# A change to a kernel

A Trainium2 kernel in Tile for eight cores. Each change is traced through the code before it is run; then its result is given, and at the end why.

## The inputs

From the reference program:

~~~python
kernel_name = 'mk_macaron_d1_jaxref_r8_922ee9'
~~~

The reference program's inputs, by name, type and shape, before any split over the cores:

~~~text
L0_attn_x: bfloat16 [8, 512, 128]
L0_attn_w1_w: bfloat16 [128, 128]
L0_attn_w1_b: bfloat16 [128]
L0_attn_v1_w: bfloat16 [128, 128]
L0_attn_v1_b: bfloat16 [128]
L0_attn_w2_w: bfloat16 [128, 128]
L0_attn_w2_b: bfloat16 [128]
L0_attn_conv_w: bfloat16 [128, 1, 3]
L0_attn_A: bfloat16 [128, 16]
L0_attn_B_ssm: bfloat16 [128, 16]
L0_attn_C_ssm: bfloat16 [128, 16]
L0_attn_D_ssm: bfloat16 [128]
L0_ffn_Wr: bfloat16 [8, 128]
L0_ffn_br: bfloat16 [8]
L0_ffn_W1: bfloat16 [8, 512, 128]
L0_ffn_b1: bfloat16 [8, 512]
L0_ffn_W2: bfloat16 [8, 128, 512]
L0_ffn_b2: bfloat16 [8, 128]
L0_ffn_ln_w: bfloat16 [128]
L0_ffn_ln_b: bfloat16 [128]
~~~

## The kernel

This version passes the check below.

~~~python
from contextlib import ExitStack
from concourse import bass, mybir
from concourse.masks import make_identity
ALL = ("core_a", "core_b", "hbm")
AF = mybir.ActivationFunctionType
OP = mybir.AluOpType
AX = mybir.AxisListType
BF = mybir.dt.bfloat16
F32 = mybir.dt.float32
NS = 16
PIECES = [(0, 126), (126, 254), (254, 382), (382, 512)]
DEPTH = 4
def input_shard_spec():
    return {"L0_attn_x": (ALL, None, None), "L0_ffn_W1": (ALL, None, None), "L0_ffn_W2": (ALL, None, None), "L0_ffn_b1": (ALL, None)}
def kernel(tc, ins, outs):
    nc = tc.nc
    V, S, G, T = nc.vector, nc.scalar, nc.gpsimd, nc.tensor
    I = {k[3:]: v for k, v in ins.items()}
    out = outs[0]
    ctx = ExitStack()
    ctx.enter_context(tc.block(name="main", schedule_with_timeline_sim=True))
    by_hand = ExitStack()
    ET = mybir.EngineType
    pool_by_hand = ExitStack()
    pool_by_hand.enter_context(tc.manual_schedule(engines={ET.Pool}))
    by_hand.enter_context(tc.manual_schedule(engines={ET.PE, ET.Activation, ET.DVE, ET.SP}))
    cp = ctx.enter_context(tc.tile_pool(name="const", bufs=1))
    wp = ctx.enter_context(tc.tile_pool(name="work", bufs=3))
    hp = ctx.enter_context(tc.tile_pool(name="hbuf", bufs=DEPTH + 3))
    pools = {tag: ctx.enter_context(tc.tile_pool(name="ps_" + tag, bufs=n, space=bass.MemoryType.PSUM)) for tag, n in (("h", 2), ("y", 2), ("u", 2), ("g", 1), ("v", 1))}
    def psm(shape, dt, tag="g"):
        return pools[tag].tile(shape, dt, name="pm_" + tag, tag="pm_" + tag)
    def const(name, shape, dt=BF):
        return cp.tile(shape, dt, name=name)
    x_bf = const("x_bf", [128, 4, 128])
    w1n = const("w1n", [128, 4, 128])
    w2n = const("w2n", [128, 512])
    b1n = const("b1n", [128, 4])
    wrn = const("wrn", [8, 128])
    wrm = const("wrm", [8, 128])
    b2 = const("b2", [8, 128])
    lnw, lnb = const("lnw", [128, 128]), const("lnb", [128, 128])
    sw1, sv1, sw2 = (const(n, [128, 128]) for n in ("sw1", "sv1", "sw2"))
    sw1m, sv1m = const("sw1m", [128, 128]), const("sv1m", [128, 128])
    kc = const("kc", [128, 3])
    abc = const("abc", [128, 3, NS])
    dss = const("dss", [128, 1])
    w2b = const("w2b", [128, 128])
    sy, sc = nc.sync, nc.scalar
    V.memset(w2b[:], 0.0)
    xs = I["attn_x"][:].rearrange("b (t p) d -> p (b t) d", p=128)
    sc.dma_start(out=w1n[:].rearrange("p j h -> p (j h)"), in_=I["ffn_W1"][:].rearrange("e (p j) h -> p (e j h)", j=4))
    sy.dma_start(out=b1n[:], in_=I["ffn_b1"][:].rearrange("e (p j) -> p (e j)", j=4))
    sc.dma_start(out=x_bf[:, 0, :], in_=xs[:, 0, :])
    sy.dma_start(out=w2n[:], in_=I["ffn_W2"][:].rearrange("e h f -> (e h) f"))
    sc.dma_start(out=wrn[:], in_=I["ffn_Wr"][:])
    sy.dma_start(out=x_bf[:, 1:4, :], in_=xs[:, 1:4, :])
    sc.dma_start(out=wrm[:, 127:128], in_=I["ffn_br"][:].unsqueeze(1))
    sy.dma_start(out=b2[:], in_=I["ffn_b2"][:])
    for i, k in enumerate("ABC"):
        sy.dma_start(out=abc[:, i, :], in_=I["attn_A" if k == "A" else f"attn_{k}_ssm"][:])
    sy.dma_start(out=dss[:], in_=I["attn_D_ssm"][:].unsqueeze(1))
    sy.dma_start(out=kc[:], in_=I["attn_conv_w"][:].rearrange("c o k -> c (o k)"))
    sy.dma_start(out=sw1[:], in_=I["attn_w1_w"][:])
    sy.dma_start(out=sw1m[:, 127:128], in_=I["attn_w1_b"][:].unsqueeze(1))
    sy.dma_start(out=sv1[:], in_=I["attn_v1_w"][:])
    sy.dma_start(out=sv1m[:, 127:128], in_=I["attn_v1_b"][:].unsqueeze(1))
    sy.dma_start(out=sw2[:], in_=I["attn_w2_w"][:])
    sy.dma_start(out=w2b[0:1, :], in_=I["attn_w2_b"][:].unsqueeze(0))
    sy.dma_start(out=lnw[:], in_=I["ffn_ln_w"][:].partition_broadcast(128))
    sy.dma_start(out=lnb[:], in_=I["ffn_ln_b"][:].partition_broadcast(128))
    b2h = const("b2h", [128, 128])
    cwp = [const(f"cwp{i}", [128, 128]) for i in range(4)]
    warm = const("warm", [128, 512])
    V.memset(warm[:], 0.0)
    for t in cwp:
        V.memset(t[:], 0.0)
    mhalf = const("mhalf", [128, 3, 1], F32)
    G.memset(mhalf[:], -0.5)
    xnb = [const(f"xnb{i}", [128, 4, 128]) for i in range(3)]
    for t in xnb:
        G.memset(t[:, :, 127:128], 1.0)
    ident = const("ident", [128, 128])
    make_identity(nc, ident[:])
    xn2T = const("xn2T", [128, 514])
    xnT = [const("xn1T", [128, 512]), xn2T[:, 1:513], const("xn3T", [128, 512])]
    res = const("res", [128, 128])
    G.memset(res[:, 127:128], -1.0)
    G.tensor_copy(out=res[:, 0:127], in_=ident[:, 0:127])
    G.affine_select(out=res[:], in_=res[:], compare_op=OP.is_ge, fill=0.0, base=126, pattern=[[0, 128]], channel_multiplier=-1)
    ones1 = const("ones1", [128, 128])
    G.memset(b2h[:], 0.0)
    def late_constants():
        G.memset(ones1[:], 0.0)
        G.memset(ones1[0:1, :], 1.0)
        G.memset(xn2T[:, 0:1], 0.0)
        G.memset(xn2T[:, 513:514], 0.0)
        G.memset(hs[0][:, :, 0:1], 0.0)
    def fold(eng, dst, src):
        shape = list(dst.shape[:-1]) + [127]
        eng.tensor_sub(out=dst[..., 0:127], in0=src[..., 0:127], in1=src[..., 127:128].to_broadcast(shape))
    w1m = const("w1m", [128, 4, 128])
    w1o = const("w1o", [128, 512])
    w2o = const("w2o", [128, 512])
    w1T = const("w1T", [128, 8, 4, 128])
    w2T = const("w2T", [128, 8, 4, 128])
    wrT = const("wrT", [128, 8])
    def prep_router():
        fold(V, wrm[:], wrn[:])
        p = psm([128, 8], BF)[:]
        T.transpose(p, wrm[:], ident[0:8, 0:8])
        V.tensor_scalar_mul(out=wrT[:], in0=p, scalar1=0.5)
    def prep_expert():
        V.tensor_copy(out=w1m[:, :, 127], in_=b1n[:])
        fold(V, w1m[:, 0:2], w1n[:, 0:2])
        fold(G, w1m[:, 2:4], w1n[:, 2:4])
        p = [psm([128, 256], BF, "u")[:] for _ in range(2)]
        q = psm([128, 512], BF, "y")[:]
        for j in range(4):
            T.transpose(p[j // 2][:, j % 2 * 128:][:, 0:128], w1m[:, j, :], ident[:])
        for j in range(4):
            T.transpose(q[:, j * 128:(j + 1) * 128], w2n[:, j::4], ident[:])
        yield
        for i in range(2):
            h = slice(i * 256, i * 256 + 256)
            V.tensor_copy(out=w1o[:, h], in_=p[i])
            send_weights(i, w1T[:, :, 2 * i:2 * i + 2], w1o[:, h])
        S.mul(w2o[:], q, -0.5)
        send_weights(2, w2T[:], w2o[:])
        yield
    def send_weights(i, dst, src):
        cc.remote_dma_broadcast_einops(dst.rearrange("p e j f -> p e (j f)"), src, remote_sem=cc.sems[i], repeat="R p f -> S p R f")
        cc.wait_inc(cc.sems[i], 16, acquire=[dst], expected_ns=(3500, 5000, 8000)[i])
    held = set()
    def hold(tag="g"):
        while tag in held:
            yield
        held.add(tag)
    def stats(srcs, eps, nm, eng=G):
        n = len(srcs)
        st = wp.tile([128, 3, 6], F32, name="st_" + nm, tag="st_" + nm)
        mv = wp.tile([128, 3, 2], F32, name="mv_" + nm, tag="mv_" + nm)
        rs = wp.tile([128, 3, 1], F32, name="rs_" + nm, tag="rs_" + nm)
        for i, src in enumerate(srcs):
            V.bn_stats(out=st[:, i, :], in_=src)
        for i in range(n):
            V.bn_aggr(out=mv[:, i, :], in_=st[:, i, :])
        eng.tensor_scalar_add(out=mv[:, 0:n, 1:2], in0=mv[:, 0:n, 1:2], scalar1=eps)
        G.tensor_tensor(out=rs[:, 0:n, :], in0=mv[:, 0:n, 1:2], in1=mhalf[:, 0:n, :], op=OP.pow)
        return [(mv[:, i, 0:1], rs[:, i, :]) for i in range(n)]
    def shifted(mean, rs):
        nb = wp.tile([128, 1], F32, name="nb")
        G.tensor_scalar(out=nb[:], in0=mean, scalar1=rs, scalar2=-1.0, op0=OP.mult, op1=OP.mult)
        return nb[:]
    def norm(src, t, k, st=None, tag="g", by_act=False):
        if st is None:
            ((mean, rs),) = stats([src[:, t, :]], 1e-5, "a")
            yield
        else:
            mean, rs = st
        if by_act:
            S.activation(out=xnb[k][:, t, 0:127], in_=src[:, t, 0:127], func=AF.Identity, bias=shifted(mean, rs), scale=rs)
        else:
            V.tensor_scalar(out=xnb[k][:, t, 0:127], in0=src[:, t, 0:127], scalar1=mean, scalar2=rs, op0=OP.subtract, op1=OP.mult)
        yield
        yield from hold(tag)
        pt = psm([128, 128], BF, tag)[:]
        T.transpose(pt, xnb[k][:, t, :], ident[:])
        yield
        S.copy(out=xnT[k][:, t * 128:(t + 1) * 128], in_=pt)
        held.discard(tag)
        yield
    ga = {}
    def gates(t, k, tag="g"):
        XT = xnT[k][:, t * 128:(t + 1) * 128]
        yield from hold(tag)
        lp = psm([128, 8], F32, tag)[:]
        T.matmul(lp, XT, wrT[:], start=True, stop=True)
        yield
        mx = wp.tile([128, 8], F32, name="mx")
        V.max(out=mx[:], in_=lp)
        ms = wp.tile([128, 1], F32, name="ms")
        V.tensor_add(out=ms[:], in0=mx[:, 0:1], in1=mx[:, 1:2])
        mk = wp.tile([128, 8], F32, name="mk")
        V.tensor_tensor(out=mk[:], in0=lp, in1=mx[:, 1:2].to_broadcast([128, 8]), op=OP.is_ge)
        yield
        th = wp.tile([128, 8], F32, name="th")
        S.activation(out=th[:], in_=lp, func=AF.Tanh, bias=ms[:], scale=-2.0)
        held.discard(tag)
        yield
        cw = wp.tile([128, 8], F32, name="cw", bufs=6)
        V.scalar_tensor_tensor(out=cw[:], in0=th[:], scalar=-1.0, in1=mk[:], op0=OP.add, op1=OP.mult)
        cwb = cwp[t]
        V.tensor_copy(out=cwb[:, 0:8], in_=cw[:])
        yield
        yield from hold(tag)
        pc = psm([128, 128], BF, tag)[:]
        T.transpose(pc, cwb[:], ident[:])
        yield
        cwT = wp.tile([128, 128], BF, name="cwT", bufs=6)
        S.copy(out=cwT[:], in_=pc)
        held.discard(tag)
        ga[k, t] = cw, cwT
        yield
    def pre(src, t, k, st=None, tag="g"):
        yield from norm(src, t, k, st, tag)
        yield from gates(t, k, tag)
    def post(src, t, k, dst, by_pool=False):
        acc = accs.pop((k, t))
        ((mean, rs),) = stats([acc], 1e-12, "z", V if k == 2 and t == 3 else G)
        xb = wp.tile([128, 128], F32, name="xb")
        G.tensor_add(out=xb[:], in0=lb2[:], in1=src[:, t, :])
        z = wp.tile([128, 128], F32, name="z")
        if by_pool:
            yield
            S.activation(out=z[:], in_=acc, func=AF.Identity, bias=shifted(mean, rs), scale=rs)
            G.tensor_mul(out=z[:], in0=z[:], in1=lw2[:])
            G.tensor_add(out=dst, in0=z[:], in1=xb[:])
            yield
            return
        V.scalar_tensor_tensor(out=z[:], in0=acc, scalar=mean, in1=lw2[:], op0=OP.subtract, op1=OP.mult)
        yield
        V.scalar_tensor_tensor(out=dst, in0=z[:], scalar=rs, in1=xb[:], op0=OP.mult, op1=OP.add)
        yield
    hT, accs = {}, {}
    def up(k, e, t):
        h = psm([128, 4, 128], F32, "h")
        for j in range(4):
            T.matmul(h[:, j, :], w1T[:, e, j, :], xnT[k][:, t * 128:(t + 1) * 128], start=True, stop=True)
        hT[k, e, t] = hp.tile([128, 4, 128], BF, name="hT", tag="hT")
        S.activation(out=hT[k, e, t][:], in_=h[:], func=AF.Gelu)
    yq, sums = [], []
    def down(k, e, t):
        cw, cwT = ga[k, t]
        hh = hT.pop((k, e, t))
        cut = [0, 4, 6, 8] if (k, t) == (2, 3) else [0, 4, 8]
        if e in cut:
            yq[:] = [e, psm([128, 4, 128], F32, "y")]
        e0, y = yq
        for j in range(4):
            T.matmul(y[:, e - e0, :], hh[:, j, :], w2T[:, e, j, :], start=(j == 0), stop=(j == 3))
        if e + 1 not in cut:
            return
        n = e + 1 - e0
        ys = wp.tile([128, 4, 128], BF, name="ys", bufs=4)
        m = 2 if k == 0 and t == 3 else n
        V.tensor_tensor(out=ys[:, 0:m], in0=y[:, 0:m], in1=cw[:, e0:e0 + m].unsqueeze(2).to_broadcast([128, m, 128]), op=OP.mult)
        for i in range(m, n):
            S.mul(ys[:, i, :], y[:, i, :], cw[:, e0 + i:e0 + i + 1])
        terms = [ys[:, i, :] for i in range(n)]
        if e == 3 or k == 2 and t < 3:
            eng = G if e == 3 else V
            sm = wp.tile([128, 2, 128], BF, name="sm", bufs=4)
            eng.tensor_add(out=sm[:], in0=ys[:, 0:2, :], in1=ys[:, 2:4, :])
            terms = [sm[:, i, :] for i in range(2)]
            if k == 2 and e == 3:
                s1 = wp.tile([128, 128], BF, name="s1", bufs=3)
                G.tensor_add(out=s1[:], in0=sm[:, 0, :], in1=sm[:, 1, :])
                terms = [s1[:]]
        if e == 3:
            sums.clear()
        sums.extend(terms)
        if e == 7:
            acc = psm([128, 128], F32, "y")
            accs[k, t] = acc[:]
            T.matmul(acc[:], xnT[k][:, t * 128:(t + 1) * 128], res[:], start=True, stop=False)
            T.matmul(acc[:], cwT[:], b2h[:], start=False, stop=False)
            for i, x in enumerate(sums):
                T.matmul(acc[:], ident[:], x, start=False, stop=(i == len(sums) - 1))
    wkT = const("wkT", [128, 5, 128])
    dg = const("dg", [128, 3 * NS + 2, 128])
    aa = const("aa", [128, 2, NS], F32)
    co = const("co", [128, 3 * NS + 2], F32)
    bo = const("bo", [128, 2, NS], F32)
    bx = const("bx", [128, 1], F32)
    def diags(d0, d1):
        n = d1 - d0
        G.affine_select(out=dg[:, d0:d1, :], in_=co[:, d0:d1].unsqueeze(2).to_broadcast([128, n, 128]), compare_op=OP.is_equal, fill=0.0, base=0, pattern=[[0, n], [-1, 128]], channel_multiplier=1)
    def prep_ssm():
        pw = lambda i: co[:, i * NS:(i + 1) * NS]
        kcf = const("kcf", [128, 3], F32)
        S.activation(out=pw(0), in_=abc[:, 0, :], func=AF.Tanh, scale=0.5)
        V.scalar_tensor_tensor(out=pw(2), in0=abc[:, 1, :], scalar=0.5, in1=abc[:, 2, :], op0=OP.mult, op1=OP.mult)
        V.tensor_scalar_mul(out=co[:, 49:50], in0=dss[:], scalar1=0.5)
        diags(32, 48)
        V.tensor_scalar(out=pw(0), in0=pw(0), scalar1=0.5, scalar2=0.5, op0=OP.mult, op1=OP.add)
        V.tensor_reduce(out=co[:, 48:49], in_=pw(2), axis=AX.X, op=OP.add)
        diags(0, 16)
        yield
        V.tensor_copy(out=aa[:, 0, :], in_=pw(0))
        V.tensor_mul(out=aa[:, 1, :], in0=pw(0), in1=pw(0))
        V.tensor_mul(out=pw(1), in0=pw(2), in1=pw(0))
        V.tensor_copy(out=bo[:, 0, :], in_=pw(1))
        V.tensor_mul(out=bo[:, 1, :], in0=pw(1), in1=pw(0))
        V.tensor_reduce(out=bx[:], in_=pw(1), axis=AX.X, op=OP.add)
        V.tensor_add(out=co[:, 48:49], in0=co[:, 48:49], in1=co[:, 49:50])
        yield
        diags(48, 50)
        diags(16, 32)
        late_constants()
        yield
        fold(G, sw1m[:], sw1[:])
        fold(G, sv1m[:], sv1[:])
        V.tensor_copy(out=kcf[:], in_=kc[:])
        yield
        yield
        wk = wp.tile([128, 3, 128], BF, name="wk", tag="wk", bufs=1)
        for i in range(3):
            V.tensor_scalar_mul(out=wk[:, i, :], in0=sw1m[:], scalar1=kcf[:, i:i + 1])
        yield
        p = psm([128, 5, 128], BF, "u")
        for i in range(3):
            T.transpose(p[:, i, :], wk[:, i, :], ident[:])
        T.transpose(p[:, 3, :], sv1m[:], ident[:])
        T.transpose(p[:, 4, :], sw2[:], ident[:])
        yield
        V.tensor_copy(out=wkT[:, 0:4, :], in_=p[:, 0:4, :])
        V.tensor_scalar_mul(out=wkT[:, 4, :], in0=p[:, 4, :], scalar1=0.5)
        yield
    DG = lambda i, s: dg[:, i * NS + s, :]
    xc = [const(f"xc{i}", [128, 2, (b - a) // 2]) for i, (a, b) in enumerate(PIECES)]
    hs = [const(f"hs{i}", [128, NS, (b - a) // 2 + 1]) for i, (a, b) in enumerate(PIECES)]
    vg = const("vg", [128, 512])
    gt = const("gt", [128, 512])
    rb, ready = [], set()
    def ssm(i):
        t0, t1 = PIECES[i]
        n, nk = t1 - t0, (t1 - t0) // 2
        H, X = hs[i], xc[i]
        uv = psm([128, 2, 256], F32, "u")
        u, v = uv[:, 0, 0:n], uv[:, 1, 0:n]
        for j in (2, 1, 0):
            T.matmul(u, wkT[:, j, :], xn2T[:, t0 + j:t1 + j], start=(j == 2), stop=(j == 0))
        T.matmul(v, wkT[:, 3, :], xn2T[:, t0 + 1:t1 + 1], start=True, stop=True)
        tu, tv = (wp.tile([128, 130], F32, name=nm, bufs=2) for nm in ("tu", "tv"))
        S.activation(out=tu[:, :n], in_=u, func=AF.Tanh, scale=0.5)
        S.activation(out=tv[:, :n], in_=v, func=AF.Tanh, scale=0.5)
        yield
        V.scalar_tensor_tensor(out=X[:].rearrange("p i k -> p k i"), in0=tu[:, :n].rearrange("p (k i) -> p k i", i=2), scalar=1.0, in1=u.rearrange("p (k i) -> p k i", i=2), op0=OP.add, op1=OP.mult)
        vs = wp.tile([128, 130], F32, name="vs", bufs=2)
        S.copy(out=vs[:, :n], in_=v)
        G.tensor_mul(out=tv[:, :n], in0=tv[:, :n], in1=vs[:, :n])
        G.tensor_add(out=vg[:, t0:t1], in0=tv[:, :n], in1=vs[:, :n])
        yield
        if i:
            r = rb.pop()
            V.scalar_tensor_tensor(out=r[:, 1:2], in0=X[:, 0, 0:1], scalar=bx[:], in1=r[:, 1:2], op0=OP.mult, op1=OP.add)
            V.scalar_tensor_tensor(out=r[:], in0=X[:, :, 0], scalar=co[:, 48:49], in1=r[:], op0=OP.mult, op1=OP.add)
            V.tensor_mul(out=gt[:, t0:t0 + 2], in0=r[:], in1=vg[:, t0:t0 + 2])
            ready.add(i - 1)
            yield
        yp = vb[:, t0:t1].rearrange("p (i k) -> p i k", i=2)
        acc = dict(start=False, skip_group_check=True)
        T.matmul(yp[:, 0, :], dg[:, 48, :], X[:, 0, :], stop=False, **acc)
        T.matmul(yp[:, 1, :], dg[:, 49, :], X[:, 1, :], stop=False, **acc)
        s0 = 0
        for m in (6, 5, 5):
            grp = range(s0, s0 + m)
            c = 1 if i else 0
            w = psm([128, m, nk + c], F32, "u")
            T.matmul(w[:, :, c:], ident[:], X[:, 1:2, :].to_broadcast([128, m, nk]), start=True, stop=False, skip_group_check=True)
            for j, s in enumerate(grp):
                T.matmul(w[:, j, c:], DG(0, s), X[:, 0, :], stop=True, **acc)
            if i:
                T.matmul(w[:, :, 0:1], ident[:], hs[i - 1][:, s0:s0 + m, -1:], stop=True, **acc)
            for j, s in enumerate(grp):
                with tc.high_priority(offset=-60):
                  V.tensor_tensor_scan(out=H[:, s, 1 - c:], data0=aa[:, 1, s:s + 1].to_broadcast([128, nk + c]), data1=w[:, j, :], initial=0.0, op0=OP.mult, op1=OP.add)
                if j % 2:
                    yield
            s0 += m
            for s in grp:
                T.matmul(yp[:, 0, :], DG(1, s), H[:, s, 0:nk], stop=(s == NS - 1), **acc)
                T.matmul(yp[:, 1, :], DG(2, s), H[:, s, 1:], stop=(s == NS - 1), **acc)
        if i < 3:
            rt = wp.tile([128, 2, NS], F32, name="rt", bufs=2)
            r = wp.tile([128, 2], F32, name="r", bufs=2)
            V.tensor_tensor(out=rt[:], in0=bo[:], in1=H[:, :, nk].unsqueeze(1).to_broadcast([128, 2, NS]), op=OP.mult)
            V.tensor_reduce(out=r[:], in_=rt[:], axis=AX.X, op=OP.add)
            rb.append(r)
        yield
        V.tensor_mul(out=gt[:, t0 + 2 * c:t1].rearrange("p (k j) -> p k j", j=2), in0=yp[:, :, c:].rearrange("p j k -> p k j"), in1=vg[:, t0 + 2 * c:t1].rearrange("p (k j) -> p k j", j=2))
        if i == 3:
            ready.add(3)
        yield
    def ssm_out(t):
        tag = "gggv"[t]
        while t not in ready:
            yield
        yield from hold(tag)
        po = psm([128, 128], F32, tag)[:]
        T.matmul(po, gt[:, t * 128:(t + 1) * 128], wkT[:, 4, :], start=True, stop=False)
        T.matmul(po, ones1[:], w2b[:], start=False, stop=True)
        yield
        V.tensor_add(out=x2[:, t, :], in0=po, in1=x1[:, t, :])
        held.discard(tag)
        yield from pre(x2, t, 2, None, tag)
    x1 = const("x1", [128, 4, 128], F32)
    x2 = const("x2", [128, 4, 128], F32)
    o = const("o", [128, 4, 128])
    every = [const(f"every{i}", [128, 8, 128]) for i in range(4)]
    lw2, lb2 = const("lw2", [128, 128], F32), const("lb2", [128, 128], F32)
    chains = []
    def start(g):
        chains.append(g)
        return g
    def pump(n=1):
        for _ in range(n):
            for g in list(chains):
                if next(g, chains) is chains:
                    chains.remove(g)
    def finish(g):
        while g in chains:
            pump()
    def seq(*gs):
        for g in gs:
            yield from g
    def after(g):
        while g in chains:
            yield
    def both(*gs):
        gs = list(gs)
        while gs:
            for g in list(gs):
                if next(g, gs) is gs:
                    gs.remove(g)
            if gs:
                yield
    cc = ctx.enter_context(tc.collective(replica_groups=[list(range(8))], shared_outs=[w1T[:], w2T[:]] + [t[:] for t in every], sems=3 + len(every)))
    vb = psm([128, 512], F32, "v")
    def keep_warm(n):
        wu = psm([128, 128], F32, "h")
        for i in range(n):
            T.matmul(wu[:], warm[:, 0:128], warm[:, 0:128], start=True, stop=True)
    S.preload_act_table(AF.Gelu)
    keep_warm(24)
    T.matmul(vb[:], warm[:, 0:128], warm[:], start=True, stop=False, skip_group_check=True)
    own = prep_expert()
    next(own)
    st = stats([x_bf[:, 0, :]], 1e-5, "a")
    next(own)
    st += stats([x_bf[:, t, :] for t in (1, 2, 3)], 1e-5, "a")
    keep_warm(14)
    norms = [norm(x_bf, t, 0, st[t], "gyug"[t]) for t in range(4)]
    gg = [gates(t, 0, "gyug"[t]) for t in range(4)]
    ssm_w = prep_ssm()
    def step(*gs):
        for g in gs:
            next(g, None)
            keep_warm(2)
    step(norms[0])
    prep_router()
    step(norms[0], norms[1], norms[0])
    step(norms[2], norms[1], gg[0])
    step(norms[3], norms[1], norms[2])
    step(gg[0], norms[2], gg[1])
    V.tensor_scalar_mul(out=b2h[0:8, :], in0=b2[:], scalar1=-0.5)
    step(gg[0], norms[3], norms[3])
    next(ssm_w)
    stream = [(k, e, t) for k in (0, 2) for t in range(4) for e in range(8)]
    for u in stream[:2]:
        up(*u)
    by_hand.close()
    pool_by_hand.close()
    tc.no_sync_barrier()
    for _ in both(*norms, *gg):
        pass
    def scales():
        G.tensor_scalar_mul(out=lw2[:], in0=lnw[:], scalar1=0.5)
        G.tensor_scalar_mul(out=lb2[:], in0=lnb[:], scalar1=0.5)
    issued = 2
    wait_for = {}
    def send(t):
        cc.remote_dma_broadcast_einops(every[t][:], o[:, t, :], remote_sem=cc.sems[3 + t], repeat="R p f -> S p R f")
        yield
    def store(t):
        cc.wait_inc(cc.sems[3 + t], 16, acquire=[every[t][:]])
        for q, r in ((sy, slice(0, 8)),) if t < 3 else ((sy, slice(0, 4)), (sc, slice(4, 8))):
            q.dma_start(out=out[r, t * 128:(t + 1) * 128, :].rearrange("r p d -> p r d"), in_=every[t][:, r])
    chain = None
    X1 = lambda t: x1[:, t, :]
    for i, (k, e, t) in enumerate(stream):
        while issued < len(stream) and issued <= i + DEPTH and (i > 31 or issued < 32):
            kk, ee, tt = stream[issued]
            if (kk, tt) in wait_for:
                finish(wait_for.pop((kk, tt)))
            up(kk, ee, tt)
            issued += 1
        down(k, e, t)
        if k == 0 and t == 0 and e == 1:
            start(ssm_w)
        if k == 0 and t == 0 and e == 4:
            scales()
        if k == 0 and e == 7:
            chain = start(seq(post(x_bf, t, 0, X1(t), t in ()), norm(x1, t, 1), after(chain), ssm(t)))
            for tt in (0, 1, 2, 3)[max(t - 1, 0):t if t < 3 else 4]:
                wait_for[2, tt] = start(ssm_out(tt))
        elif k == 2 and e == 7:
            start(seq(post(x2, t, 2, o[:, t, :]), send(t)))
        if k == 2 and e == 6 and t:
            store(t - 1)
        pump()
        if i == 31:
            while chains:
                pump()
    while chains:
        pump()
    store(3)
    ctx.close()
~~~

## The check

Each version is built for the chip and then run in the instruction-level simulator with its race detector on. The run must end, and the outputs must be finite and agree with the reference within bounds. A version can fail by a data race, a semaphore race, a deadlock, NaN or inf, wrong values, a read of memory that it has not written, or a refusal by the build. The simulator fills memory that was never written with NaN and refuses most reads of bytes that still belong to an earlier tile. Tile gives a tile its slot at its first write; tiles of one tag take their slots in the order in which the code first writes them, while other ready work may be reordered; a deadlock over slots is found when the kernel is built.

## Change 1, to the kernel above

~~~diff
--- before.py
+++ after.py
@@ -145,8 +145,7 @@
             V.bn_stats(out=st[:, i, :], in_=src)
         for i in range(n):
             V.bn_aggr(out=mv[:, i, :], in_=st[:, i, :])
-        eng.tensor_scalar_add(out=mv[:, 0:n, 1:2], in0=mv[:, 0:n, 1:2], scalar1=eps)
-        G.tensor_tensor(out=rs[:, 0:n, :], in0=mv[:, 0:n, 1:2], in1=mhalf[:, 0:n, :], op=OP.pow)
+        G.tensor_scalar(out=rs[:, 0:n, :], in0=mv[:, 0:n, 1:2], scalar1=eps, scalar2=-0.5, op0=OP.add, op1=OP.pow)
         return [(mv[:, i, 0:1], rs[:, i, :]) for i in range(n)]
     def shifted(mean, rs):
         nb = wp.tile([128, 1], F32, name="nb")
~~~

### Trace

1. The diff has one hunk, inside `stats`.
 - It removes `eng.tensor_scalar_add(out=mv[:, 0:n, 1:2], ...)`, an in-place add of eps on the variance column of `mv`, on Pool or (for the last post) on VectorE.
 - It removes the Pool `tensor_tensor` with `in1=mhalf[:, 0:n, :]` and `op=OP.pow`.
 - It adds one Pool `tensor_scalar` from `mv[:, 0:n, 1:2]` to `rs[:, 0:n, :]`, with immediates eps and -0.5 and ops add then pow.
 - No PSUM bank, explicit semaphore or pool tag changes. The parameter `eng` and the tile `mhalf` lose their uses.

2. Is the arithmetic the same? Before, `mv` variance became var + eps, then rs = (var + eps)^(-0.5). Now op0 adds `scalar1=eps` and op1 raises the result to `scalar2=-0.5`, with the tensor value as the base. `shifted` uses the same two-operation form, `scalar2=-1.0, op0=OP.mult, op1=OP.mult`, though multiplication does not reveal operand order. The sequence op0 then op1 on the running value matches `op0=OP.mult, op1=OP.add` in `prep_ssm`, where tanh is scaled by 0.5 and then 0.5 is added. The two forms give the same value up to rounding.

3. Does any reader need the variance column with eps added? `stats` returns `(mv[:, i, 0:1], rs[:, i, :])`. Column 0 is the mean, which neither version changes after `bn_aggr`. `norm`, `shifted` and `post` take only those two. Column 1 has no reader but the new instruction.

4. Shapes by call. First call: n = 1, input `mv[:, 0:1, 1:2]` is [128,1,1] and output `rs[:, 0:1, :]` is [128,1,1]. Second call: n = 3, input [128,3,1] with a step of two fp32 elements, output [128,3,1]. Every later `norm` or `post`: n = 1. The counts agree and all dtypes are F32. Each tile has three rows, so no index leaves it.

5. Who writes the bytes read? `V.bn_stats` fills `st[:, i, :]` for i below n, and `V.bn_aggr` fills both columns of `mv[:, i, :]` for the same i. The new read covers exactly rows 0..n-1, so no NaN fill is read. `rs` rows 0..n-1 are written before their use as scalars.

6. Is the new instruction legal on Pool? Its operands are both SBUF tiles from `wp`; the Trainium skill's GPSIMD page forbids only PSUM to that engine, and neither operand is there. Pool already runs `OP.pow` in the removed line, and `shifted` holds a dual-op Pool `tensor_scalar`. The combination of add with an immediate pow is not printed elsewhere, and the Trainium skill does not say whether a given ALU op is barred from this form. That leaves a small residual build risk, with no line pointing to a refusal.

7. Ordering: does dropping an instruction drop a wait? The removed add sat between `bn_aggr` on VectorE and pow on Pool. The new instruction reads what `bn_aggr` wrote, so Tile records VectorE to Pool directly. For the last post, `eng` was V, giving VectorE, VectorE, Pool; it is now VectorE, Pool. The in-place write to `mv` beside the mean readers is gone, which leaves fewer hazards. On Pool, the GPSIMD page warns that consecutive instructions are no barrier between Q7 cores, but the add-to-pow dependency is now inside one instruction and stays in each partition.

8. Slots: `st`, `mv` and `rs` have three slots each. The two opening calls take two slots of each, and each `mv` tile lives until those of the four `norms` that use it have read its means. The third call comes in a later `norm` or `post`. First writes keep their order: `st` by `bn_stats`, `mv` by `bn_aggr`, `rs` by the Pool instruction. Releases depend on the same last readers, so no new cycle over slots arises.

9. The hand-scheduled part: Pool is in `pool_by_hand`, and two calls each issue one Pool instruction fewer at the same place. Each still waits only on VectorE `bn_aggr`, which precedes it with no wait on a later Pool result. In the first call, VectorE's `fold` and the aggregates do not wait on this Pool result either. Hand order therefore gains no cycle.

10. `G.memset(mhalf[:], -0.5)` stays as a write with no reader. It precedes other Pool work and nothing waits on it; a written but unread constant causes no uninitialised read. SBUF does not grow.

11. Weighing: no ordering, slot or value fault was found. The riskiest new access is the Pool read of `mv[:, 0:n, 1:2]`, closed by `V.bn_aggr(out=mv[:, i, :], ...)` over the same rows. The leftover doubt is the builder's acceptance of pow as op1 on Pool, and a shifted automatic schedule after the hand part. The forecast is that the version passes.

Verdict before the run: it passes the check (chance of passing: 90 in 100).

### Result

The version was refused by the build.

~~~text
AssertionError: tensor_scalar on nc.gpsimd: op0=add and op1=pow must each be one of bypass, add, subtract, mult, max, min, is_equal, is_gt, is_ge, is_le, is_lt, the Pool engine's TENSOR_SCALAR op set (neuron-cc: NCC_IXCG966 "Instruction engine check failed (Pool)"; a bit-vector op pair is a Vector-engine-only form there, NCC_IBIR766). not_equal and the bit-vector ops run on nc.vector.tensor_scalar; divide, pow, mod and abs_max on neither engine's tensor_scalar
~~~

## Why change 1 failed

Another version passed the same check. Against the failing version:

~~~diff
--- before.py
+++ after.py
@@ -145,7 +145,8 @@
             V.bn_stats(out=st[:, i, :], in_=src)
         for i in range(n):
             V.bn_aggr(out=mv[:, i, :], in_=st[:, i, :])
-        G.tensor_scalar(out=rs[:, 0:n, :], in0=mv[:, 0:n, 1:2], scalar1=eps, scalar2=-0.5, op0=OP.add, op1=OP.pow)
+        eng.tensor_scalar_add(out=mv[:, 0:n, 1:2], in0=mv[:, 0:n, 1:2], scalar1=eps)
+        G.tensor_tensor(out=rs[:, 0:n, :], in0=mv[:, 0:n, 1:2], in1=mhalf[:, 0:n, :], op=OP.pow)
         return [(mv[:, i, 0:1], rs[:, i, :]) for i in range(n)]
     def shifted(mean, rs):
         nb = wp.tile([128, 1], F32, name="nb")
@@ -242,7 +243,7 @@
             return
         n = e + 1 - e0
         ys = wp.tile([128, 4, 128], BF, name="ys", bufs=4)
-        m = 2 if k == 0 and t == 3 else n
+        m = 2 if (k, t) in ((0, 3), (2, 0), (2, 1)) else n
         V.tensor_tensor(out=ys[:, 0:m], in0=y[:, 0:m], in1=cw[:, e0:e0 + m].unsqueeze(2).to_broadcast([128, m, 128]), op=OP.mult)
         for i in range(m, n):
             S.mul(ys[:, i, :], y[:, i, :], cw[:, e0 + i:e0 + i + 1])
~~~

The build stops at the added line `G.tensor_scalar(out=rs[:, 0:n, :], in0=mv[:, 0:n, 1:2], scalar1=eps, scalar2=-0.5, op0=OP.add, op1=OP.pow)`. The message gives the rule: on `nc.gpsimd`, both ops of a `tensor_scalar` must come from bypass, add, subtract, mult, max, min and five comparisons. `add` is in that set and `pow` is not, so `op1=OP.pow` is the offending operand. The message adds that pow is on neither engine's `tensor_scalar`, so moving the line to VectorE would not help. The first traced call, `st = stats([x_bf[:, 0, :]], 1e-5, "a")`, already issues it. Shapes, dtypes and data order play no part.

The repair in hunk 1 restores two instructions: `eng.tensor_scalar_add(...)`, whose one op is add, and a Pool `tensor_tensor` with `in1=mhalf[:, 0:n, :]` and `op=OP.pow`. The exponent is then a tensor that `G.memset(mhalf[:], -0.5)` fills, and the instruction is a different one, which the refused `tensor_scalar` op set does not govern. This removes the illegal instruction itself and computes the same (var + eps)^(-0.5).

On a chip. The build refuses this version, so no program exists and nothing reaches a chip.

The trace in hindsight. Step 6 went wrong. It took the removed `op=OP.pow` line and the dual-op `tensor_scalar` in `shifted` as near-evidence, though the first is a `tensor_tensor` and the second uses `OP.mult` twice; neither shows pow in a Pool `tensor_scalar`. It did note that the combination is printed nowhere else, yet treated that as a small residual risk, and step 11 named the right doubt and then forecast a pass.

The printed code held a warning: the passing version keeps a whole constant, `mhalf`, filled with -0.5, only to be the second operand of pow, while it uses scalar immediates freely elsewhere. Such a detour suggests that the immediate form is unavailable. The rule itself is not on a skill page.

Step 2 also cited `prep_ssm` for op order, but that line runs on `V`, not Pool. The ordering, slot and arithmetic findings of the other steps have no bearing on the refusal.

To carry over. When a change fuses two Pool instructions into one `tensor_scalar`, check each ALU op against that instruction's own op set on that engine; pow in a Pool `tensor_tensor` does not license pow in `tensor_scalar`.
